# A change to a kernel

A Trainium2 kernel in Tile. Each change is traced through the code before it is run; then its result is given, and at the end why.

## The inputs

From the reference program:

~~~python
kernel_name = 'mk_seq_postln_d1_jaxref_r8_f17f9a'
_drawn_inputs = setup_inputs
def setup_inputs(seed: int=0):
    np.random.seed(seed)
    _w = jnp.asarray
    def _L0_attn_setup():
        import jax, jax.numpy as jnp
        import numpy as np
        H, KV, HD, HID = (32, 8, 128, 512)
        THETA, FACTOR, HI_FF, LO_FF, ORIG_MAX = (500000.0, 8.0, 4.0, 1.0, 1024)
        def _llama3_inv_freq():
            inv = 1.0 / THETA ** (np.arange(0, HD, 2, dtype=np.float64) / HD)
            wavelen = 2.0 * np.pi / inv
            low_wl = ORIG_MAX / LO_FF
            high_wl = ORIG_MAX / HI_FF
            smooth = (ORIG_MAX / wavelen - LO_FF) / (HI_FF - LO_FF)
            scaled = np.where(wavelen > low_wl, inv / FACTOR, inv)
            mid = (wavelen <= low_wl) & (wavelen >= high_wl)
            scaled = np.where(mid, (1 - smooth) * inv / FACTOR + smooth * inv, scaled)
            return scaled.astype(np.float32)
        def _rope_cos_sin(T):
            inv = _llama3_inv_freq()
            pos = np.arange(T, dtype=np.float32)
            freqs = pos[:, None] * inv[None, :]
            emb = np.concatenate([freqs, freqs], axis=-1)
            return (jnp.asarray(np.cos(emb)), jnp.asarray(np.sin(emb)))
        def _rotate_half(x):
            x1, x2 = jnp.split(x, 2, axis=-1)
            return jnp.concatenate([-x2, x1], axis=-1)
        key = jax.random.key(seed)
        ks = jax.random.split(key, 5)
        s = 1.0 / np.sqrt(HID)
        return {'x': jax.random.normal(ks[0], (1, 256, HID), jnp.float32), 'wq': jax.random.normal(ks[1], (HID, H * HD), jnp.float32) * s, 'wk': jax.random.normal(ks[2], (HID, KV * HD), jnp.float32) * s, 'wv': jax.random.normal(ks[3], (HID, KV * HD), jnp.float32) * s, 'wo': jax.random.normal(ks[4], (H * HD, HID), jnp.float32) * s}
    _L0_attn_in = _L0_attn_setup()
    def _L0_ffn_setup():
        import jax, jax.numpy as jnp
        import numpy as np
        RMS_EPS = 1e-05
        key = jax.random.key(seed)
        k1, k2, k3, k4 = jax.random.split(key, 4)
        B, S, H, I = (1, 256, 512, 1792)
        x = jax.random.normal(k1, (B, S, H), dtype=jnp.float32)
        ln_w = jnp.ones((H,), dtype=jnp.float32)
        gate_w = jax.random.normal(k2, (I, H), dtype=jnp.float32) * 0.02
        up_w = jax.random.normal(k3, (I, H), dtype=jnp.float32) * 0.02
        down_w = jax.random.normal(k4, (H, I), dtype=jnp.float32) * 0.02
        return {'x': x, 'ln_w': ln_w, 'gate_w': gate_w, 'up_w': up_w, 'down_w': down_w}
    _L0_ffn_in = _L0_ffn_setup()
    _d = {'L0_attn_x': _L0_attn_in['x'], 'L0_attn_wq': _L0_attn_in['wq'], 'L0_attn_wk': _L0_attn_in['wk'], 'L0_attn_wv': _L0_attn_in['wv'], 'L0_attn_wo': _L0_attn_in['wo'], 'L0_ffn_ln_w': _L0_ffn_in['ln_w'], 'L0_ffn_gate_w': _L0_ffn_in['gate_w'], 'L0_ffn_up_w': _L0_ffn_in['up_w'], 'L0_ffn_down_w': _L0_ffn_in['down_w']}
    _x0 = _d['L0_attn_x']
    _d['L0_attn_x'] = jax.random.normal(jax.random.fold_in(jax.random.key(seed), 1), (1, 1024, 512), dtype=_x0.dtype)
    del _x0
    return _d
def setup_inputs(seed=0):
    import zlib
    import numpy as np
    out = dict(_drawn_inputs(seed))
    spreads = {'L0_ffn_ln_w': (1.0, 0.2)}
    factors = {}
    for name, (base, spread) in spreads.items():
        noise = np.random.default_rng([zlib.crc32(name.encode()), seed]).standard_normal(out[name].shape)
        drawn = base * np.exp(spread * noise) if base else spread * noise
        out[name] = jnp.asarray(drawn.astype(out[name].dtype))
    for name, factor in factors.items():
        out[name] = (out[name] * factor).astype(out[name].dtype)
    return out
~~~

## The kernel

This version passes the check below.

~~~python
import math
from collections import deque
from contextlib import ExitStack
import concourse.bass as bass
import concourse.tile as tile
from concourse import mybir
from concourse._compat import with_exitstack
from concourse.masks import make_identity
F32 = mybir.dt.float32
AF = mybir.ActivationFunctionType
ALU = mybir.AluOpType
AX = mybir.AxisListType
PSUM = bass.MemoryType.PSUM
P = 128
T = 1024
HID = 512
HEADS = 32
KV = 8
HD = 128
REP = HEADS // KV
INNER = 1792
NT = T // P
NC = HID // P
NI = INNER // P
W = 512
Q = 32
B = P // Q
VW = 2 * HD
EPS = 1e-5
MASKED = -3.0e38
ORDER = [7, 0, 6, 1, 5, 2, 4, 3]
ARRIVAL = 21
COPY = 3
HEAVY = 33 + 36 + 32
CARRIED = 24
AHEAD = 3
HELD = 6
KEPT = 14
@with_exitstack
def kernel_body(
    ctx: ExitStack,
    tc: tile.TileContext,
    x: bass.AP,
    wq: bass.AP,
    wk: bass.AP,
    wv: bass.AP,
    wo: bass.AP,
    ln_w: bass.AP,
    gate_t: bass.AP,
    up_t: bass.AP,
    down_t: bass.AP,
    rope_cos: bass.AP,
    rope_sin: bass.AP,
    out: bass.AP,
):
    nc = tc.nc
    scale = 1.0 / math.sqrt(HD)
    def pool(name, bufs, **kw):
        return ctx.enter_context(tc.tile_pool(name=name, bufs=bufs, **kw))
    const = pool("const", 1)
    small = pool("small", 8)
    wide = pool("wide", 1)
    qp = pool("qp", 2)
    wp = pool("wp", 2)
    cp = pool("cp", 11)
    ps_s = pool("ps_s", 2, space=PSUM)
    ps_m = pool("ps_m", 4, space=PSUM)
    def matmul(*args, **kw):
        tc.keep_in_program_order(nc.tensor.matmul(*args, **kw))
    def turn(dst, src):
        tc.keep_in_program_order(nc.tensor.transpose(dst, src, ident))
    def pair(name):
        return ps_s.tile([P, 2 * W], F32, tag="pair", name=name)
    def mbank(name):
        return ps_m.tile([P, W], F32, tag="mbank", name=name)
    def stat(tag, name):
        return small.tile([P, 1], F32, tag=tag, name=name)
    def piece(name):
        return cp.tile([P, T], F32, tag="c", name=name)
    res = [const.tile([P, HID], F32, tag=f"res{i}", name=f"res{i}") for i in range(NT)]
    for i in range(NT):
        nc.sync.dma_start(res[i], x[i * P : (i + 1) * P, :])
    ident = const.tile([P, P], F32, tag="ident", name="ident")
    make_identity(nc, ident)
    mask = const.tile([P, Q], F32, tag="mask", name="mask")
    nc.gpsimd.memset(mask, 0.0)
    for h in range(REP):
        nc.gpsimd.affine_select(
            mask[h * Q : (h + 1) * Q, :],
            mask[h * Q : (h + 1) * Q, :],
            pattern=[[-1, Q]],
            base=0,
            channel_multiplier=1,
            compare_op=ALU.is_ge,
            fill=MASKED,
        )
    eps = const.tile([P, 2], F32, tag="eps", name="eps")
    nc.gpsimd.memset(eps[:, 0:1], EPS)
    nc.gpsimd.memset(eps[:, 1:2], EPS * EPS)
    lnw = const.tile([P, NC], F32, tag="lnw", name="lnw")
    mvs = const.tile([P, NT, 2], F32, tag="mvs", name="mvs")
    rs = const.tile([P, 2, NT], F32, tag="rs", name="rs")
    def statistics(i, mv, name):
        parts = small.tile([P, 6], F32, tag="bn", name=f"{name}_bn{i}")
        nc.vector.bn_stats(parts, res[i])
        nc.vector.bn_aggr(mv, parts)
    with ExitStack() as att:
        ap = att.enter_context(tc.tile_pool(name="ap", bufs=2))
        wqp = att.enter_context(tc.tile_pool(name="wqp", bufs=6))
        xy = att.enter_context(tc.tile_pool(name="xy", bufs=1))
        xT = wide.tile([P, NC, T], F32, tag="wide", name="xT")
        cos, sin = piece("cos"), piece("sin")
        wvs, wks, wqs, wos = {}, {}, {}, {}
        def load_wv(m):
            t = piece(f"wv{m}").rearrange("p (c f) -> p c f", c=NC)
            src = wv[:, m * VW : (m + 1) * VW]
            nc.sync.dma_start(t, src.rearrange("(c p) f -> p c f", p=P))
            wvs[m] = t
        def load_wk(g):
            t = ap.tile([P, NC, HD], F32, tag="wk", name=f"wk{g}")
            src = wk[:, g * HD : (g + 1) * HD]
            nc.sync.dma_start(t, src.rearrange("(c p) f -> p c f", p=P))
            nc.gpsimd.tensor_scalar(t, t, scale, 1.0, ALU.mult, ALU.mult)
            wks[g] = t
        def load_wq(n):
            if n >= HEADS:
                return
            t = wqp.tile([P, NC, HD], F32, tag="wq", name=f"wq{n}")
            src = wq[:, n * HD : (n + 1) * HD]
            nc.sync.dma_start(t, src.rearrange("(c p) f -> p c f", p=P))
            wqs[n] = t
        def load_wo(g):
            t = wp.tile([P, REP, HID], F32, tag="w", name=f"wo{g}")
            src = wo[g * REP * HD : (g + 1) * REP * HD, :]
            nc.sync.dma_start(t, src.rearrange("(c p) f -> p c f", p=P))
            wos[g] = t
        load_wk(0)
        load_wq(0)
        nc.sync.dma_start(cos, rope_cos)
        nc.sync.dma_start(sin, rope_sin)
        for n in range(1, 4):
            load_wq(n)
        load_wv(0)
        load_wk(1)
        load_wo(0)
        nc.sync.dma_start(lnw, ln_w.rearrange("(c p) -> p c", p=P))
        for i in range(NT):
            pt = mbank(f"xt_ps{i}").rearrange("p (c t) -> p c t", c=NC)
            for c in range(NC):
                turn(pt[:, c, :], res[i][:, c * P : (c + 1) * P])
            nc.vector.tensor_copy(xT[:, :, i * P : (i + 1) * P], pt)
        kTs, qTs, vs = {}, {}, {}
        def values(m, j):
            if j % 4 == 0:
                vs[m, j // 4] = piece(f"v{m}_{j // 4}").rearrange("p (j f) -> p j f", j=4)
            pv = mbank(f"v_ps{m}_{j}")[:, :VW]
            for c in range(NC):
                matmul(
                    pv,
                    lhsT=xT[:, c, j * P : (j + 1) * P],
                    rhs=wvs[m][:, c, :],
                    start=(c == 0),
                    stop=(c == NC - 1),
                )
                if c == NC - 1:
                    nc.scalar.copy(vs[m, j // 4][:, j % 4, :], pv)
                yield VW / W
        def project(dst, w, h, name):
            ts = slice(h * W, (h + 1) * W)
            ps = mbank(f"{name}_ps{h}")
            for c in range(NC):
                matmul(
                    ps,
                    lhsT=w[:, c, :],
                    rhs=xT[:, c, ts],
                    start=(c == 0),
                    stop=(c == NC - 1),
                )
                if c < NC - 1:
                    yield 1
            a = ap.tile([P, W], F32, tag="rope_a", name=f"{name}_a{h}")
            b = ap.tile([P, W], F32, tag="rope_b", name=f"{name}_b{h}")
            nc.vector.tensor_tensor(a, ps, cos[:, ts], ALU.mult)
            nc.vector.tensor_tensor(b[:64, :], ps[64:, :], sin[64:, ts], ALU.mult)
            nc.vector.tensor_tensor(b[64:, :], ps[:64, :], sin[:64, ts], ALU.mult)
            shape = "p (n q) -> p n q"
            if len(dst.shape) == 3:
                a, b = a.rearrange(shape, q=Q), b.rearrange(shape, q=Q)
            nc.gpsimd.tensor_tensor(dst, a, b, ALU.add)
            yield 1
        def project_keys(g, h):
            if h == 0:
                kTs[g] = piece(f"kT{g}")
            yield from project(kTs[g][:, h * W : (h + 1) * W], wks[g], h, f"k{g}")
        def project_queries(g, head, h):
            if head == h == 0:
                qTs[g] = qp.tile([P, T // Q, REP, Q], F32, tag="q", name=f"qT{g}")
            if h == 0:
                load_wq(g * REP + head + 4)
            n = W // Q
            dst = qTs[g][:, h * n : (h + 1) * n, head, :]
            yield from project(dst, wqs[g * REP + head], h, f"q{g}_{head}")
        def projections(g):
            keys = [(NC, project_keys(g, h)) for h in range(2)]
            return keys + [
                (NC, project_queries(g, a, h)) for a in range(REP) for h in range(2)
            ]
        def some_values(m, js):
            return [(NC * VW / W, values(m, j)) for j in js]
        def scores(g, t, qT, kT, x):
            n = (t + 1) * Q
            u = f"{g}_{t}"
            s = pair(f"s{u}")
            for k0 in range(0, n, W):
                k1 = min(n, k0 + W)
                matmul(
                    s[:, k0:k1],
                    lhsT=qT[:, t, :, :].rearrange("p h q -> p (h q)"),
                    rhs=kT[:, k0:k1],
                    start=True,
                    stop=True,
                )
            nc.vector.tensor_tensor(s[:, t * Q : n], s[:, t * Q : n], mask, ALU.add)
            nmax = stat("nmax", f"nmax{u}")
            nc.vector.tensor_reduce(nmax, s[:, :n], AX.X, ALU.max, negate=True)
            p = piece(f"p{u}")
            total = stat("total", f"total{u}")
            nc.scalar.activation(p[:, :n], s[:, :n], AF.Exp, bias=nmax, accum_out=total)
            share = stat("share", f"share{u}")
            nc.vector.reciprocal(share, total)
            nc.gpsimd.tensor_scalar(
                p[:, :n], p[:, :n], share, 1.0, ALU.mult, ALU.mult
            )
            nc.vector.transpose(
                x[:, : t + 1, t % B, :],
                p[:, :n].rearrange("p (b k) -> p b k", k=Q),
            )
        def side(i):
            return ("s", NT // 2) if i < NT // 2 else ("l", NT)
        def gather(g, i, x):
            tag, n = side(i)
            y = xy.tile([P, n, REP, P], F32, tag=f"y{tag}", name=f"y{g}_{i}")
            for h in range(REP):
                for b in range(B):
                    nc.sync.dma_start(
                        y[b * Q : (b + 1) * Q, : i + 1, h, :],
                        x[h * Q : (h + 1) * Q, b : B * (i + 1) : B, :, :].rearrange(
                            "p j t q -> p j (t q)"
                        ),
                    )
            return y
        def project_out(g, i, oT, u):
            y = mbank(f"y{u}")
            for h in range(REP):
                matmul(
                    y,
                    lhsT=oT[:, h * P : (h + 1) * P],
                    rhs=wos[g][:, h, :],
                    start=(h == 0),
                    stop=(h == REP - 1),
                )
                if h == REP - 1:
                    nc.vector.tensor_tensor(res[i], y, res[i], ALU.add)
                    if g == KV - 1:
                        statistics(i, mvs[:, ORDER.index(i), :], "ln1")
                yield 1
        held, store = [], []
        class Late:
            def __init__(self, g, i, y, at):
                self.at = at + ARRIVAL
                self.work = self.pieces(g, i, y)
            def pieces(self, g, i, y):
                u = f"{g}_{i}"
                o = mbank(f"o{u}")
                col = (g % 2) * HD
                keep = g == KV - 2 and len(held) < HELD
                for j in range(i + 1):
                    matmul(
                        o,
                        lhsT=vs[g // 2, j // 4][:, j % 4, col : col + HD],
                        rhs=y[:, j, :, :].rearrange("p h q -> p (h q)"),
                        start=(j == 0),
                        stop=(j == i),
                    )
                    if j < i:
                        yield 1
                if keep:
                    if len(held) % 2 == 0:
                        store.append(piece(f"held{len(held) // 2}"))
                    oT = store[-1][:, (len(held) % 2) * W :][:, :W]
                    held.append((REP, project_out(g, i, oT, u)))
                else:
                    oT = ap.tile([P, W], F32, tag="oT", name=f"oT{u}")
                nc.scalar.copy(oT, o)
                self.at = now + COPY
                yield 1
                if not keep:
                    yield from project_out(g, i, oT, u)
        class Early:
            def __init__(self, pieces):
                self.total = sum(units for units, _ in pieces)
                self.work = (u for _, piece_of in pieces for u in piece_of)
                self.done = 0.0
            def step(self):
                units = next(self.work, 0)
                self.done += units
                return units
        now = 0.0
        late = deque()
        def run(until, early, pace):
            nonlocal now
            while now < until:
                if late and late[0].at <= now:
                    units = next(late[0].work, 0)
                    if not units:
                        late.popleft()
                elif early.done < min(pace, early.total):
                    units = early.step()
                else:
                    break
                now += units
            while early.done < min(pace - 2, early.total):
                now += early.step()
        for _, piece_of in projections(0):
            for _ in piece_of:
                pass
        load_wq(REP + 4)
        for g in range(KV):
            todo = []
            if g == 0:
                todo += some_values(0, range(NT))
            if g + 1 < KV:
                m = g // 2 + 1
                half = range(4) if g % 2 == 0 else range(4, NT)
                more = projections(g + 1)
                todo += more[:5]
                if m < KV // 2:
                    todo += some_values(m, half)
                todo += more[5:]
            else:
                todo = held
            early = Early(todo)
            slots = T // Q
            slot = (early.total + HEAVY - (CARRIED if g == 0 else 0)) / slots
            due = now
            for p, i in enumerate(ORDER):
                if p == 1 and g % 2 == 0 and g // 2 + 1 < KV // 2:
                    load_wv(g // 2 + 1)
                if p == 4 and g + 1 < KV:
                    load_wo(g + 1)
                if p == 4 and g + 2 < KV:
                    load_wk(g + 2)
                tag, n = side(i)
                x = xy.tile([P, n * B, B, Q], F32, tag=f"x{tag}", name=f"x{g}_{i}")
                for b in range(1, B):
                    nc.gpsimd.memset(x[:, i * B + b, :b, :], 0.0)
                for b in range(B):
                    t = i * B + b
                    scores(g, t, qTs[g], kTs[g], x)
                    now += (t + 1) * Q / W
                    if b == B - 1:
                        late.append(Late(g, i, gather(g, i, x), now))
                    due += slot
                    done = p * B + b + 1
                    if g + 1 < KV:
                        run(due, early, early.total * (done + AHEAD) / slots)
                    else:
                        run(due, early, (early.total - KEPT) * done / slots)
                    due = min(due, now)
            assert g + 1 == KV or early.done == early.total
        while late:
            run(now + 1, early, early.total)
            if late and early.done >= early.total:
                now = max(now, late[0].at)
        while early.done < early.total:
            early.step()
    with ExitStack() as ffn:
        gp = ffn.enter_context(tc.tile_pool(name="gp", bufs=2))
        fp = ffn.enter_context(tc.tile_pool(name="fp", bufs=1))
        nT = wide.tile([P, NC, T], F32, tag="wide", name="nT")
        def factors(k0, k1):
            var = mvs[:, k0:k1, 1]
            nc.scalar.activation(rs[:, 0, k0:k1], var, AF.Sqrt, bias=eps[:, 0:1])
            nc.scalar.activation(
                rs[:, 1, k0:k1], var, AF.Sqrt, bias=eps[:, 1:2], scale=1.0 + EPS
            )
            nc.vector.reciprocal(rs[:, :, k0:k1], rs[:, :, k0:k1])
        def normed(k):
            i = ORDER[k]
            n = gp.tile([P, W], F32, tag="v4", name=f"n{i}")
            nc.vector.tensor_scalar(
                n, res[i], mvs[:, k, 0:1], rs[:, 1, k : k + 1], ALU.subtract, ALU.mult
            )
            pt = mbank(f"nt_ps{i}").rearrange("p (c t) -> p c t", c=NC)
            for c in range(NC):
                turn(pt[:, c, :], n[:, c * P : (c + 1) * P])
            nc.vector.tensor_tensor(
                nT[:, :, i * P : (i + 1) * P],
                pt,
                lnw.unsqueeze(2).to_broadcast([P, NC, P]),
                ALU.mult,
            )
        for k0, k1 in ((0, 6), (6, 7)):
            factors(k0, k1)
            for k in range(k0, k1):
                normed(k)
        half = NC // 2
        t0, t1 = slice(0, W), slice(W, T)
        a11, a12 = nT[:, :half, t0], nT[:, half:, t0]
        a21, a22 = nT[:, :half, t1], nT[:, half:, t1]
        sums = qp.tile([P, 4, half, W], F32, tag="q", name="ns")
        s1, s2, s3, s4 = (sums[:, k] for k in range(4))
        nc.vector.tensor_tensor(s1, a21, a22, ALU.add)
        def blocks(m, k, src):
            w = piece(f"w{k}_{m}").rearrange("p (c h f) -> p c h f", c=NC, h=2)
            for h in range(2):
                c0 = (m + h * NI // 2) * P
                nc.sync.dma_start(
                    w[:, :, h, :],
                    src[:, c0 : c0 + P].rearrange("(c p) f -> p c f", p=P),
                )
            b11, b12 = w[:, :half, 0, :], w[:, :half, 1, :]
            b21, b22 = w[:, half:, 0, :], w[:, half:, 1, :]
            t = piece(f"t{k}_{m}").rearrange("p (n c f) -> p n c f", n=4, c=half)
            u1, u2, u3, u4 = (t[:, n] for n in range(4))
            nc.gpsimd.tensor_tensor(u1, b12, b11, ALU.subtract)
            nc.gpsimd.tensor_tensor(u2, b22, u1, ALU.subtract)
            nc.gpsimd.tensor_tensor(u3, b22, b12, ALU.subtract)
            nc.gpsimd.tensor_tensor(u4, u2, b21, ALU.subtract)
            return b11, b21, b22, u1, u2, u3, u4
        def product(out, w, x):
            for c in range(half):
                matmul(
                    out,
                    lhsT=w[:, c, :],
                    rhs=x[:, c, :],
                    start=(c == 0),
                    stop=(c == half - 1),
                )
            return out
        def lower(m, k, w):
            u = f"{k}_{m}"
            pb = pair(f"pb{u}")
            p4 = product(pb[:, W:], w[6], a22)
            p5 = product(pb[:, :W], w[3], s1)
            return p5, p4
        def strassen(m, k, w, p5, p4, c11, c12, c21, c22):
            b11, b21, b22, u1, u2, u3, u4 = w
            u = f"{k}_{m}"
            def bank(name):
                return mbank(f"{name}{u}")
            def kept(tag):
                return gp.tile([P, W], F32, tag=tag, name=f"{tag}{u}")
            p1, p2 = product(bank("p1"), b11, a11), product(bank("p2"), b21, a12)
            p1s, v2, v3, v4 = kept("p1s"), kept("v2"), kept("v3"), kept("v4")
            nc.scalar.copy(p1s, p1)
            nc.vector.tensor_tensor(c11, p2, p1s, ALU.add)
            p6 = product(bank("p6"), u2, s2)
            nc.vector.tensor_tensor(v2, p6, p1s, ALU.add)
            nc.vector.tensor_tensor(v4, p5, v2, ALU.add)
            p7 = product(bank("p7"), u3, s3)
            nc.vector.tensor_tensor(v3, p7, v2, ALU.add)
            nc.vector.tensor_tensor(c22, p5, v3, ALU.add)
            nc.vector.tensor_tensor(c21, v3, p4, ALU.subtract)
            p3 = product(bank("p3"), b22, s4)
            nc.vector.tensor_tensor(c12, p3, v4, ALU.add)
        hT = {}
        for m in range(NI // 2):
            wg, wu = blocks(m, "g", gate_t), blocks(m, "u", up_t)
            pg, pu = lower(m, "g", wg), lower(m, "u", wu)
            if m == 0:
                factors(NT - 1, NT)
                normed(NT - 1)
                nc.vector.tensor_tensor(s2, s1, a11, ALU.subtract)
                nc.vector.tensor_tensor(s3, a11, a21, ALU.subtract)
                nc.vector.tensor_tensor(s4, a12, s2, ALU.subtract)
            for k in (m, m + NI // 2):
                hT[k] = fp.tile([P, T], F32, tag=f"h{k}", name=f"hT{k}")
            at = [(m, t0), (m + NI // 2, t0), (m, t1), (m + NI // 2, t1)]
            gs = [
                fp.tile([P, W], F32, tag=f"g{n}", name=f"g{n}_{m}") for n in range(4)
            ]
            strassen(m, "g", wg, *pg, *gs)
            for g in gs:
                nc.scalar.activation(g, g, AF.Silu)
            hs = [hT[k][:, ts] for k, ts in at]
            strassen(m, "u", wu, *pu, *hs)
            for g, h in zip(gs, hs):
                nc.gpsimd.tensor_tensor(h, h, g, ALU.mult)
            if m == 0:
                for k, i in enumerate(ORDER):
                    nc.vector.tensor_scalar(
                        res[i],
                        res[i],
                        mvs[:, k, 0:1],
                        rs[:, 0, k : k + 1],
                        ALU.subtract,
                        ALU.mult,
                    )
        wd, at = [], 0
        for name, rows, t in (
            ("wd0", 8, qp.tile([P, 8, W], F32, tag="q", name="wd0")),
            ("wd1", 4, wp.tile([P, 4, W], F32, tag="w", name="wd1")),
            ("wd2", 2, wp.tile([P, 4, W], F32, tag="w", name="wd2")),
        ):
            for r in range(0, rows, 2):
                nc.sync.dma_start(
                    t[:, r : r + 2, :],
                    down_t[at * P : (at + 2) * P, :].rearrange("(c p) f -> p c f", p=P),
                )
                wd += [t[:, r, :], t[:, r + 1, :]]
                at += 2
        for i in range(NT):
            y = mbank(f"f{i}")
            for m in range(NI):
                matmul(
                    y,
                    lhsT=hT[m][:, i * P : (i + 1) * P],
                    rhs=wd[m],
                    start=(m == 0),
                    stop=(m == NI - 1),
                )
            nc.vector.tensor_tensor(res[i], y, res[i], ALU.add)
            mv = small.tile([P, 2], F32, tag="mv", name=f"ln2_mv{i}")
            statistics(i, mv, "ln2")
            r = stat("rstd", f"ln2_r{i}")
            nc.scalar.activation(r, mv[:, 1:2], AF.Sqrt, bias=eps[:, 0:1])
            nc.vector.reciprocal(r, r)
            o = gp.tile([P, W], F32, tag="v2", name=f"o{i}")
            nc.vector.tensor_scalar(o, res[i], mv[:, 0:1], r, ALU.subtract, ALU.mult)
            nc.sync.dma_start(out[i * P : (i + 1) * P, :], o)
def _rope_tables():
    import numpy as np
    theta, factor, hi_ff, lo_ff, orig_max = 500000.0, 8.0, 4.0, 1.0, 1024
    inv = 1.0 / theta ** (np.arange(0, HD, 2, dtype=np.float64) / HD)
    wavelen = 2.0 * np.pi / inv
    low_wl = orig_max / lo_ff
    high_wl = orig_max / hi_ff
    smooth = (orig_max / wavelen - lo_ff) / (hi_ff - lo_ff)
    scaled = np.where(wavelen > low_wl, inv / factor, inv)
    mid = (wavelen <= low_wl) & (wavelen >= high_wl)
    scaled = np.where(mid, (1 - smooth) * inv / factor + smooth * inv, scaled)
    freqs = np.arange(T, dtype=np.float32)[:, None] * scaled.astype(np.float32)[None, :]
    cos, sin = np.cos(freqs).T, np.sin(freqs).T
    return (
        np.ascontiguousarray(np.concatenate([cos, cos])),
        np.ascontiguousarray(np.concatenate([sin, -sin])),
    )
def kernel(**inputs):
    import numpy as np
    from concourse import bacc
    from concourse.bass_utils import run_bass_kernel_spmd
    given = {k: np.asarray(a) for k, a in inputs.items()}
    cos, sin = _rope_tables()
    arrays = {
        "x": given["L0_attn_x"].reshape(T, HID),
        "wq": given["L0_attn_wq"],
        "wk": given["L0_attn_wk"],
        "wv": given["L0_attn_wv"],
        "wo": given["L0_attn_wo"],
        "ln_w": given["L0_ffn_ln_w"],
        "gate_t": given["L0_ffn_gate_w"].T,
        "up_t": given["L0_ffn_up_w"].T,
        "down_t": given["L0_ffn_down_w"].T,
        "rope_cos": cos,
        "rope_sin": sin,
    }
    arrays = {k: np.ascontiguousarray(a) for k, a in arrays.items()}
    nc = bacc.Bacc("TRN2", target_bir_lowering=False, num_devices=1)
    args = [
        nc.dram_tensor(k, a.shape, mybir.dt.from_np(a.dtype), kind="ExternalInput").ap()
        for k, a in arrays.items()
    ]
    out = nc.dram_tensor("out", (T, HID), F32, kind="ExternalOutput").ap()
    with tile.TileContext(nc) as tc:
        kernel_body(tc, *args, out)
    r = run_bass_kernel_spmd(nc, [arrays], core_ids=[0])
    return r.results[0]["out"].reshape(1, T, HID)
~~~

## The check

Each version is built for the chip and then run in the instruction-level simulator with its race detector on. The run must end, and the outputs must be finite and agree with the reference within bounds. A version can fail by a data race, a semaphore race, a deadlock, NaN or inf, wrong values, a read of memory that it has not written, or a refusal by the build. The simulator fills memory that was never written with NaN and refuses most reads of bytes that still belong to an earlier tile. Tile gives a tile its slot at its first write; tiles of one tag take their slots in the order in which the code first writes them, while other ready work may be reordered; a deadlock over slots is found when the kernel is built.

## Change 1, to the kernel above

~~~diff
--- before.py
+++ after.py
@@ -35,7 +35,8 @@
 CARRIED = 24
 AHEAD = 3
 HELD = 6
-KEPT = 14
+KEPT = 8
+LEAST = 2
 @with_exitstack
 def kernel_body(
     ctx: ExitStack,
@@ -261,10 +262,12 @@
                 )
                 if h == REP - 1:
                     nc.vector.tensor_tensor(res[i], y, res[i], ALU.add)
-                    if g == KV - 1:
+                    parts[i] += 1
+                    if parts[i] == KV:
                         statistics(i, mvs[:, ORDER.index(i), :], "ln1")
                 yield 1
         held, store = [], []
+        parts = [0] * NT
         class Late:
             def __init__(self, g, i, y, at):
                 self.at = at + ARRIVAL
@@ -307,19 +310,22 @@
                 return units
         now = 0.0
         late = deque()
-        def run(until, early, pace):
+        def run(until, early, pace, least=0, limit=None):
             nonlocal now
+            limit = early.total if limit is None else limit
+            filled = 0
             while now < until:
                 if late and late[0].at <= now:
                     units = next(late[0].work, 0)
                     if not units:
                         late.popleft()
-                elif early.done < min(pace, early.total):
+                elif early.done < min(pace, limit) or (filled < least and early.done < limit):
                     units = early.step()
                 else:
                     break
                 now += units
-            while early.done < min(pace - 2, early.total):
+                filled += units
+            while early.done < min(pace - 2, limit):
                 now += early.step()
         for _, piece_of in projections(0):
             for _ in piece_of:
@@ -341,7 +347,14 @@
                 todo = held
             early = Early(todo)
             slots = T // Q
-            slot = (early.total + HEAVY - (CARRIED if g == 0 else 0)) / slots
+            slot = early.total + HEAVY
+            if g == 0:
+                slot -= CARRIED
+            elif g == KV - 2:
+                slot -= HELD * REP
+            elif g == KV - 1:
+                slot -= KEPT
+            slot /= slots
             due = now
             for p, i in enumerate(ORDER):
                 if p == 1 and g % 2 == 0 and g // 2 + 1 < KV // 2:
@@ -363,9 +376,9 @@
                     due += slot
                     done = p * B + b + 1
                     if g + 1 < KV:
-                        run(due, early, early.total * (done + AHEAD) / slots)
+                        run(due, early, early.total * (done + AHEAD) / slots, LEAST)
                     else:
-                        run(due, early, (early.total - KEPT) * done / slots)
+                        run(due, early, 0, LEAST, early.total - KEPT)
                     due = min(due, now)
             assert g + 1 == KV or early.done == early.total
         while late:
~~~

### Trace

1. Hunks in order.
 - `KEPT` goes from 14 to 8, and `LEAST = 2` is new.
 - `statistics` in `project_out` is now called at `parts[i] == KV`. It touches `mvs[:, ORDER.index(i), :]` and `res[i]`.
 - `parts = [0] * NT` is a Python counter.
 - `run` gets `least`, `limit` and `filled`. This alters the PE order of late and early work, and so the lifetimes of `mbank`, `c`, `xl/xs` and `yl/ys`.
 - `slot` loses `HELD * REP` = 24 for g=6 and 8 for g=7.
 - The g=7 call becomes pace 0, least 2, limit `early.total - KEPT`.

2. Name order. `parts` is bound after `def project_out`, but generators run only after `projections(0)`, so the closure finds it. `parts[i] += 1` mutates an element, so no `nonlocal` is needed. This closes.

3. Who writes `mvs`? Column `ORDER.index(i)` is written only when the eighth add into `res[i]` is traced. Each group g adds once per i, through `project_out(g, i, ...)`. For the kept blocks of g=6 the add comes only from the `held` generators, which only `Early` drives. Every held generator must therefore be drained. Readers are `factors(0, 6)`, `factors(6, 7)`, `factors(7, 8)`, `normed` and the last `res` scaling.

4. How is `held` drained? At g=7, `todo = held` and `early = Early(todo)` fix `self.total = sum(units ...)` at that moment. The work generator iterates over the same live list, but `step` is called only while `early.done < early.total`. If an entry is appended after g=7 begins, the total does not count it, and the closing loop `while early.done < early.total` leaves it untouched. The question is whether all six entries exist when g=7 begins.

5. When is an entry appended? `held.append` comes after the PV loop of a `Late`, in the step of its last PV matmul. The six blocks follow `ORDER`: i=7,0,6,1,5,2, with 8+1+7+2+6+3 = 27 PV units. The queue is FIFO, so everything left over from g=5 comes first. Call that leftover L. Group 6 must execute L + 27 late units.

6. How much late work can g=6 execute? `now` advances only by units done. Scores take 33 (528/16). `projections(7)` is 10*4 = 40, and no values are due since m=4. `slot` is (40+101-24)/32 = 3.656, so `due` ends at most 117 after the start. `run` takes a late step only while `now < until`. The trailing loop forces early work up to pace-2, and all 40 early units are done by the end. The last slot stops within one unit of 117, so late work is at most about 117-33-40 = 44, perhaps 45. Before the change the budget was 141, hence 68 late units.

7. How large is L? For g=0 the budget is early + 101 - 24, which leaves 44 to 45 late units. That group creates 36+32 = 68, so at least 23 remain. Groups 1 to 5 have budget early + 101: 68 late units against 68 created. The leftover can fall only by the overshoot of the last step, under 1 per group, and it grows when `due = min(due, now)` discards idle time.

8. Check of L by hand on g=5 (early total 48, slot 4.656), even from a favourable leftover of 17. Slot 4 ends the scores of i=7 near 17.6, so that block starts at 38.6. Around slot 16 `now` is about 76 against `due` 74.5. Block i=2 is pushed near 108.5 and becomes ready at 129.5. In slot 31 its third PV runs and the copy delay begins. In slots 31 and 32 early is exhausted at 48 and `due` is cut to `now`, near 144.8. Left over are 4 projection units of i=2, then 9 for i=4 and 8 for i=3, so L = 21. From the true 23 it stays in the same range.

9. Trace of g=6 with L=21 (X: 4 units, A: 9, C: 8).
 - Slot 1: scores 1.81, X gets 2, early is forced to 3, `now` 6.8 against `due` 3.66.
 - Slots 2 to 4: `now` is already past `due`, so no late step.
 - Slot 8: A reaches its fifth PV.
 - Slot 12: `now` near 44.9, 13 late units done.
 - Slot 16: about 21 done, the old backlog just cleared.
 - Slot 22: about 29 done, so PV of i=7 ends and held entry 1 exists.
 - Slot 28: about 36 or 37, entry 3 at i=6.
 - Slot 32: 44 to 45. Blocks i=7,0,6,1 are appended and i=5 is at or just short of its last PV. Block i=2 needs 48.
 `held` therefore has four or five entries when g=7 starts, never six for this L.

10. Does the slower late work close a slot cycle first? `yl` and `xl` have one buffer each. Transposes of slots 17 to 20 need x of i=5, which needs the gather of i=6, which needs y of i=7 free after PV unit 29. Tag `c` has 11 slots: cos, sin, kT6, kT7, v3_0 and v3_1 leave five for p17 to p21. Scores 22 and 23 still fit in the two `pair` buffers, and the PV is issued in slot 22 or 23, before scores 24 would block. For i=6, unit 37 falls near slot 28 or 29. With one held piece, p25 to p28 fit, and scores 29 and 30 fit in `pair`. The margin is about a slot, but it closes on these counts.

11. What happens in g=7? `early.total` is 16 or 20. The remaining g=6 blocks run in g=7 from the late queue. `keep = g == KV - 2 and len(held) < HELD` is true for i=2 (and for i=5 if still open), so its `oT` is stored and its generator appended, without a direct `project_out`. `Early` stops at 16 or 20, so the generator for i=2 is never run. `parts[2]` ends at 7 and column 5 of `mvs` is never written. With total 16, column 4 (i=5) is missing as well.

12. Does g=7 itself stall? Leftover plus up to 12 early units keep `now` moving until i=7 becomes ready, during the third or fourth block. The final `while late` loop moves `now` to `late[0].at`. That closes. PSUM: one early bank and one late bank are open at a time in four `mbank` buffers, in PE program order. That closes too.

13. First read: `factors(0, 6)` takes `mvs[:, 0:6, 1]` into the `Sqrt` activation, which includes column 5 (i=2). No instruction ever writes those bytes. The missing add into `res[2]` would also give wrong values, but this read is met first.

14. Weighing. The forecast is a read of unwritten `mvs` column 5, following from a late budget of 45 against a need near 48. It holds on every schedule, since the trace order is fixed in Python. Second is a deadlock over `c`, `pair`, `xl` and `yl`, with a margin of one slot. A pass would need the leftover at or below 18, which g=0's 23 makes unlikely.

Verdict before the run: it reads memory that it has not written, or goes out of bounds (chance of passing: 12 in 100).

### Result

The version deadlocked.

~~~text
DeadlockException: Deadlock detected!
Tile wo7_5664 (needed by I-5665, InstDMACopy from kernel.py::136) is waiting for a slot of tag 'w' of pool 'wp' (bufs=2); all of that tag's slots are held by wo5_4053, wo6_4879.
Tile x6_6_5479 (needed by I-5480, InstMemset from kernel.py::369) is waiting for a slot of tag 'xl' of pool 'xy' (bufs=1); all of that tag's slots are held by x6_7_5286.
Tile y6_7_5361 (needed by I-5362, InstDMACopy from kernel.py::246) is waiting for a slot of tag 'yl' of pool 'xy' (bufs=1); all of that tag's slots are held by y5_4_5163.
Tile x6_1_5571 (needed by I-5572, InstMemset from kernel.py::369) is waiting for a slot of tag 'xs' of pool 'xy' (bufs=1); all of that tag's slots are held by x6_0_5379.
Tile y6_0_5452 (needed by I-5453, InstDMACopy from kernel.py::246) is waiting for a slot of tag 'ys' of pool 'xy' (bufs=1); all of that tag's slots are held by y5_3_5266.
Tile p6_27_5545 (needed by I-5547, InstActivation from kernel.py::229) is waiting for a slot of tag 'c' of pool 'cp' (bufs=11); all of that tag's slots are held by cos_130, kT6_4481, kT7_5307, p6_24_5489, p6_25_5508, p6_26_5525, sin_131, v2_0_2292, v2_1_3118, v3_0_3946, v3_1_4772.
Tile s6_5_5592 (needed by I-5593, InstMatmult from kernel.py::70) is waiting for a slot of tag 'pair' of pool 'ps_s' (bufs=2); all of that tag's slots are held by s6_27_5539, s6_4_5575.
If the tiles on a line above must be live at the same time, raise bufs= for their tag or give some of them another tag.
  line 588, in kernel: with tile.TileContext(nc) as tc:
~~~

## Trying a fix

The message closes a cycle: `s6_5` needs a `pair` slot held by `s6_27`; its Exp needs a `c` slot for `p6_27`; `p6_24` to `p6_26` wait for `x6_6`, which waits for `x6_7`, whose gather `y6_7` waits for `y5_4`. That tile is free only after five PV matmuls of block (5,4), the last two of which PE order puts after `s6_5`. The printed ids fit 13 late units before that block; 16 run before slot 14, so three of its five are issued. `slot -= HELD * REP` set this off: it lowers `slot` from 4.406 to 3.656 from slot 1, although g=6 first repays g=5's backlog with its projections. The saving arises only at its own kept blocks. The repair tried here restores early late-work budget; dropping that branch does so, and unused allowance is cut by `due = min(due, now)`.

~~~diff
--- before.py
+++ after.py
@@ -351,6 +351,4 @@
             if g == 0:
                 slot -= CARRIED
-            elif g == KV - 2:
-                slot -= HELD * REP
             elif g == KV - 1:
                 slot -= KEPT
~~~

With `slot` at 4.406, the fifth PV of (5,4) falls in slot 9, before `s6_25`, so the gather chain opens. The held list is the hidden risk: the recount puts the third PV of i=2 in slot 30, leaving six entries and a g=7 total of 24. In g=7, y6_4 is released by slot 5 and y6_3 by slot 8. A miscounted backlog of a few units is the remaining risk; a pass is likely. Chance of passing: 88 in 100.

The patched version passed the check.

The pass confirms that the build no longer deadlocks, and that group 7's new pace and `KEPT = 8` can stay. It does not confirm the unit counts, and the patched version was not run on a chip. The patch cures the fault, since it changes where PE's PV matmuls are traced. It gives up group 6's deduction for kept blocks. `run` is another place to mend, by issuing the overdue block before the scores that need it.

## Why change 1 failed

The rule comes from the message and the code: a slot must not wait on a PE instruction queued behind its own waiter. `tc.keep_in_program_order` fixes that queue, and `late` is served first in, first out.

Nothing in the code ties a block's PV matmuls to the scores that depend on them. Only the rate of 141/32 units a slot protected these lines, about 10 units more than 117/32 over the first 13 slots.

On a chip. The build stops while the instructions are being ordered, so no program exists and nothing reaches a chip.

The trace in hindsight. Step 10 went wrong. It asked about the cycle only from x of i=5 onward and never tested x of i=6. Its count of tag `c`, "five for p17 to p21", holds only once group 5's PV work is done, and no such count was made for the earlier blocks. While that work is open, `v2_0` and `v2_1` are live too, which leaves three slots.

The number behind this came from steps 8 and 9. Starting from 17, step 8 ended at 21, a growth of 4. It then claimed that the true 23 "stays in the same range", and step 9 used 21. The 13 units that the first try counts ahead of block (5,4), with the 17 of its last two blocks, make 30. Step 9's "Slot 8: A reaches its fifth PV" is therefore false. So is its "the old backlog just cleared" at slot 16, where it counts about 21 late units against a backlog of 30. Its later lines on the held entries, and the total of 16 or 20 in step 11, rest on that. Step 6's 45 late units less 30 leave 15, enough for only the first two entries.

Step 14 called the `mvs` read certain on every schedule, although the deadlock comes first. That second fault is not run here. The patched version passes, so it does not read `mvs` unwritten; it keeps group 6's old rate, at which a recount finds all six `held` entries in place before group 7.

To carry over. When a change delays deferred PE work that frees tiles whose slots later work needs, walk the blocks traced while that work is still open. Count every live tile of each tag, the previous group's included, up to the first scores that cannot get a slot.
